# Semaphore accounting for score tiles in the general (out-of-window) cross-attention path, with an initial clear of its accumulator

A Trainium2 kernel in raw Bass, reviewed for correctness before it was run.

## The reference

~~~python
import numpy as np
import jax
import jax.numpy as jnp
def _softmax(x, axis=-1):
    return jax.nn.softmax(x, axis=axis)
def _gelu(x):
    return jax.nn.gelu(x, approximate=True)
def _silu(x):
    return jax.nn.silu(x)
def _sigmoid(x):
    return jax.nn.sigmoid(x)
def _layernorm(x, axis=-1, eps=1e-05):
    m = jnp.mean(x, axis=axis, keepdims=True)
    v = jnp.var(x, axis=axis, keepdims=True)
    return (x - m) / jnp.sqrt(v + eps)
def _scatter_add(tgt, idx, src, axis=0):
    return tgt.at[idx].add(src)
def _segment_sum(src, seg, n):
    return jax.ops.segment_sum(src, seg, n)
kernel_name = 'mk_decoder_postln_d1_seqx_r8_43f6bc'
def setup_inputs(seed: int=0):
    np.random.seed(seed)
    _w = jnp.asarray
    def _rec_inputs():
        import jax
        import jax.numpy as jnp
        _rk = jax.random.key(seed)
        x = -0.0003929 + 0.9999 * jax.random.normal(jax.random.fold_in(_rk, 1), (8, 56, 256), jnp.float32)
        _lenS = 56 - jax.random.randint(jax.random.fold_in(_rk, 7), (8,), 0, max(1, 56 // 4) + 1, jnp.int32)
        _lenS2 = 1500 - jax.random.randint(jax.random.fold_in(_rk, 8), (8,), 0, max(1, 1500 // 4) + 1, jnp.int32)
        _ctx_2048P = jax.random.normal(jax.random.fold_in(_rk, 11), (8, 16, 256), jnp.float32)
        _ctx_2048c = jax.random.dirichlet(jax.random.fold_in(_rk, 511), 0.3 * jnp.ones((16,), jnp.float32), (8, 1500))
        _ctx_2048t = jnp.einsum('bsk,bkd->bsd', _ctx_2048c, _ctx_2048P)
        _ctx_2048t = _ctx_2048t * jax.lax.rsqrt(jnp.mean(jnp.square(_ctx_2048t)) + 1e-12) * 0.953939
        ctx_2048 = -1.39393e-06 + 0.999914 * (_ctx_2048t + 0.3 * jax.random.normal(jax.random.fold_in(_rk, 611), (8, 1500, 256), jnp.float32))
        itok_BxS_0_1023 = jax.random.randint(jax.random.fold_in(_rk, 12), (8, 56), 0, 128, jnp.int32)
        return (x, ctx_2048, itok_BxS_0_1023)
    x, ctx_2048, itok_BxS_0_1023 = _rec_inputs()
    def _L0_attn_setup():
        import jax, jax.numpy as jnp
        import numpy as np
        N_HEAD = 16
        N_EMBD = 256
        HEAD_DIM = N_EMBD // N_HEAD
        key = jax.random.key(seed)
        kx, kqkv, kp = jax.random.split(key, 3)
        B, S = (2, 256)
        x = jax.random.normal(kx, (B, S, N_EMBD), dtype=jnp.float32)
        scale = 1.0 / np.sqrt(N_EMBD)
        Wqkv = jax.random.uniform(kqkv, (3 * N_EMBD, N_EMBD), dtype=jnp.float32, minval=-scale, maxval=scale)
        Wproj = jax.random.uniform(kp, (N_EMBD, N_EMBD), dtype=jnp.float32, minval=-scale, maxval=scale)
        return {'x': x, 'Wqkv': Wqkv, 'Wproj': Wproj}
    _L0_attn_all = _L0_attn_setup()
    _L0_attn_in = {k: v for k, v in _L0_attn_all.items() if k in ('Wqkv', 'Wproj')}
    del _L0_attn_all
    def _L0_xattn_setup():
        import jax, jax.numpy as jnp
        import numpy as np
        B, Lq, Lk = (2, 512, 128)
        Q_DIM, KV_DIM = (256, 256)
        H, HD = (16, 128)
        KVC, QC, R = (64, 96, 64)
        LOOKBACK = 8
        NEG = -1e+30
        def _rope(x, L):
            half = x.shape[-1] // 2
            inv_freq = 1.0 / 10000.0 ** (jnp.arange(half, dtype=jnp.float32) / half)
            ang = jnp.arange(L, dtype=jnp.float32)[:, None] * inv_freq
            cos, sin = (jnp.cos(ang), jnp.sin(ang))
            x1, x2 = (x[..., :half], x[..., half:])
            return jnp.concatenate([x1 * cos - x2 * sin, x1 * sin + x2 * cos], axis=-1)
        key = jax.random.key(seed)
        ks = jax.random.split(key, 11)
        def w(k, shape, fan_in):
            return jax.random.normal(k, shape, jnp.float32) / np.sqrt(fan_in).astype(np.float32)
        return {'q': jax.random.normal(ks[0], (B, Lq, Q_DIM), jnp.float32), 'kv': jax.random.normal(ks[1], (B, Lk, KV_DIM), jnp.float32), 'seg_id': jnp.sort(jax.random.randint(ks[2], (B, Lq), 0, Lk), axis=-1), 'W_kvc': w(ks[3], (KV_DIM, KVC), KV_DIM), 'W_dq': w(ks[4], (Q_DIM, QC), Q_DIM), 'W_uq': w(ks[5], (QC, H * HD), QC), 'W_qr': w(ks[6], (QC, H * R), QC), 'W_uk': w(ks[7], (KVC, H * HD), KVC), 'W_kr': w(ks[8], (KVC, R), KVC), 'W_uv': w(ks[9], (KVC, H * HD), KVC), 'W_o': w(ks[10], (H * HD, Q_DIM), H * HD)}
    _L0_xattn_all = _L0_xattn_setup()
    _L0_xattn_in = {k: v for k, v in _L0_xattn_all.items() if k in ('W_kvc', 'W_dq', 'W_uq', 'W_qr', 'W_uk', 'W_kr', 'W_uv', 'W_o')}
    del _L0_xattn_all
    def _L0_ffn_setup():
        import jax, jax.numpy as jnp
        import numpy as np
        EPS = 1e-08
        def _rmsnorm(x, g):
            return g * (x * jax.lax.rsqrt(jnp.mean(x * x, axis=-1, keepdims=True) + EPS))
        def _act_quant(x):
            scale = 127.0 / jnp.clip(jnp.max(jnp.abs(x), axis=-1, keepdims=True), 0.0001, None)
            y = jnp.clip(jnp.round(x * scale), -128, 127) / scale
            return x + jax.lax.stop_gradient(y - x)
        def _ternary_quant(w):
            s = jnp.mean(jnp.abs(w))
            wq = jnp.round(jnp.tanh(w / (s + EPS))) * jnp.arctanh(s)
            return w + jax.lax.stop_gradient(wq - w)
        def _linear_bit(x, w, g):
            xq = _act_quant(_rmsnorm(x, g))
            wq = _ternary_quant(w)
            return jnp.einsum('bsd,od->bso', xq, wq)
        key = jax.random.key(seed)
        k = jax.random.split(key, 4)
        B, S, D, H = (4, 256, 256, 1024)
        std_up = float(np.sqrt(2.0 / (D + H)))
        std_dn = float(np.sqrt(2.0 / (H + D)))
        return {'x': jax.random.normal(k[0], (B, S, D), dtype=jnp.float32), 'w1': jax.random.normal(k[1], (H, D), dtype=jnp.float32) * std_up, 'g1': jnp.ones((D,), dtype=jnp.float32), 'w2': jax.random.normal(k[2], (H, D), dtype=jnp.float32) * std_up, 'g2': jnp.ones((D,), dtype=jnp.float32), 'w3': jax.random.normal(k[3], (D, H), dtype=jnp.float32) * std_dn, 'g3': jnp.ones((H,), dtype=jnp.float32)}
    _L0_ffn_all = _L0_ffn_setup()
    _L0_ffn_in = {k: v for k, v in _L0_ffn_all.items() if k in ('w1', 'g1', 'w2', 'g2', 'w3', 'g3')}
    del _L0_ffn_all
    return {'x': x, 'ctx_2048': ctx_2048, 'itok_BxS_0_1023': itok_BxS_0_1023, 'L0_attn_Wqkv': _L0_attn_in['Wqkv'], 'L0_attn_Wproj': _L0_attn_in['Wproj'], 'L0_xattn_W_kvc': _L0_xattn_in['W_kvc'], 'L0_xattn_W_dq': _L0_xattn_in['W_dq'], 'L0_xattn_W_uq': _L0_xattn_in['W_uq'], 'L0_xattn_W_qr': _L0_xattn_in['W_qr'], 'L0_xattn_W_uk': _L0_xattn_in['W_uk'], 'L0_xattn_W_kr': _L0_xattn_in['W_kr'], 'L0_xattn_W_uv': _L0_xattn_in['W_uv'], 'L0_xattn_W_o': _L0_xattn_in['W_o'], 'L0_ffn_w1': _L0_ffn_in['w1'], 'L0_ffn_g1': _L0_ffn_in['g1'], 'L0_ffn_w2': _L0_ffn_in['w2'], 'L0_ffn_g2': _L0_ffn_in['g2'], 'L0_ffn_w3': _L0_ffn_in['w3'], 'L0_ffn_g3': _L0_ffn_in['g3']}
def reference(x, ctx_2048, itok_BxS_0_1023, L0_attn_Wqkv, L0_attn_Wproj, L0_xattn_W_kvc, L0_xattn_W_dq, L0_xattn_W_uq, L0_xattn_W_qr, L0_xattn_W_uk, L0_xattn_W_kr, L0_xattn_W_uv, L0_xattn_W_o, L0_ffn_w1, L0_ffn_g1, L0_ffn_w2, L0_ffn_g2, L0_ffn_w3, L0_ffn_g3):
    import jax
    import jax.numpy as jnp
    def _L0_attn_ref(x, Wqkv, Wproj):
        import jax, jax.numpy as jnp
        import numpy as np
        N_HEAD = 16
        N_EMBD = 256
        HEAD_DIM = N_EMBD // N_HEAD
        B, S, E = x.shape
        qkv = x @ Wqkv.T
        q, k, v = jnp.split(qkv, 3, axis=2)
        q = q.reshape(B, S, N_HEAD, HEAD_DIM).transpose(0, 2, 1, 3)
        k = k.reshape(B, S, N_HEAD, HEAD_DIM).transpose(0, 2, 1, 3)
        v = v.reshape(B, S, N_HEAD, HEAD_DIM).transpose(0, 2, 1, 3)
        scores = jnp.einsum('bhqd,bhkd->bhqk', q, k) / jnp.sqrt(jnp.float32(HEAD_DIM))
        causal = jnp.tril(jnp.ones((S, S), dtype=bool))
        scores = jnp.where(causal[None, None, :, :], scores, -jnp.inf)
        weights = jax.nn.softmax(scores, axis=-1)
        out = jnp.einsum('bhqk,bhkd->bhqd', weights, v)
        out = out.transpose(0, 2, 1, 3).reshape(B, S, E)
        return out @ Wproj.T
    def _L0_xattn_ref(q, kv, seg_id, W_kvc, W_dq, W_uq, W_qr, W_uk, W_kr, W_uv, W_o):
        import jax, jax.numpy as jnp
        import numpy as np
        B, Lq, Lk = (2, 512, 128)
        Q_DIM, KV_DIM = (256, 256)
        H, HD = (16, 128)
        KVC, QC, R = (64, 96, 64)
        LOOKBACK = 8
        NEG = -1e+30
        def _rope(x, L):
            half = x.shape[-1] // 2
            inv_freq = 1.0 / 10000.0 ** (jnp.arange(half, dtype=jnp.float32) / half)
            ang = jnp.arange(L, dtype=jnp.float32)[:, None] * inv_freq
            cos, sin = (jnp.cos(ang), jnp.sin(ang))
            x1, x2 = (x[..., :half], x[..., half:])
            return jnp.concatenate([x1 * cos - x2 * sin, x1 * sin + x2 * cos], axis=-1)
        b, lq, _ = q.shape
        lk = kv.shape[1]
        kv_c = kv @ W_kvc
        q_c = q @ W_dq
        q_nope = (q_c @ W_uq).reshape(b, lq, H, HD).transpose(0, 2, 1, 3)
        q_rope = (q_c @ W_qr).reshape(b, lq, H, R).transpose(0, 2, 1, 3)
        k_nope = (kv_c @ W_uk).reshape(b, lk, H, HD)
        v = (kv_c @ W_uv).reshape(b, lk, H, HD)
        k_rope = kv_c @ W_kr
        q_rope = _rope(q_rope, lq)
        k_rope = _rope(k_rope, lk)
        scale = 1.0 / np.sqrt(HD + R).astype(np.float32)
        scores = (jnp.einsum('bhqd,bkhd->bhqk', q_nope, k_nope) + jnp.einsum('bhqr,bkr->bhqk', q_rope, k_rope)) * scale
        k_ids = jnp.arange(lk)[None, None, :]
        qs = seg_id[:, :, None]
        good = (k_ids <= qs) & (k_ids >= qs - LOOKBACK)
        scores = jnp.where(good[:, None, :, :], scores, NEG)
        attn = jax.nn.softmax(scores, axis=-1)
        out = jnp.einsum('bhqk,bkhd->bqhd', attn, v).reshape(b, lq, H * HD)
        return out @ W_o
    def _L0_ffn_ref(x, w1, g1, w2, g2, w3, g3):
        import jax, jax.numpy as jnp
        import numpy as np
        EPS = 1e-08
        def _rmsnorm(x, g):
            return g * (x * jax.lax.rsqrt(jnp.mean(x * x, axis=-1, keepdims=True) + EPS))
        def _act_quant(x):
            scale = 127.0 / jnp.clip(jnp.max(jnp.abs(x), axis=-1, keepdims=True), 0.0001, None)
            y = jnp.clip(jnp.round(x * scale), -128, 127) / scale
            return x + jax.lax.stop_gradient(y - x)
        def _ternary_quant(w):
            s = jnp.mean(jnp.abs(w))
            wq = jnp.round(jnp.tanh(w / (s + EPS))) * jnp.arctanh(s)
            return w + jax.lax.stop_gradient(wq - w)
        def _linear_bit(x, w, g):
            xq = _act_quant(_rmsnorm(x, g))
            wq = _ternary_quant(w)
            return jnp.einsum('bsd,od->bso', xq, wq)
        swish = jax.nn.silu(_linear_bit(x, w1, g1))
        x_v = _linear_bit(x, w2, g2)
        h = swish * x_v
        return _linear_bit(h, w3, g3)
    x = _layernorm(x + _L0_attn_ref(x, L0_attn_Wqkv, L0_attn_Wproj), axis=-1)
    x = _layernorm(x + _L0_xattn_ref(x, ctx_2048, itok_BxS_0_1023, L0_xattn_W_kvc, L0_xattn_W_dq, L0_xattn_W_uq, L0_xattn_W_qr, L0_xattn_W_uk, L0_xattn_W_kr, L0_xattn_W_uv, L0_xattn_W_o), axis=-1)
    x = _layernorm(x + _L0_ffn_ref(x, L0_ffn_w1, L0_ffn_g1, L0_ffn_w2, L0_ffn_g2, L0_ffn_w3, L0_ffn_g3), axis=-1)
    return x
_drawn_inputs = setup_inputs
def setup_inputs(seed=0):
    import zlib
    import numpy as np
    out = dict(_drawn_inputs(seed))
    spreads = {'L0_ffn_g1': (1.0, 0.2), 'L0_ffn_g2': (1.0, 0.2), 'L0_ffn_g3': (1.0, 0.2)}
    factors = {}
    for name, (base, spread) in spreads.items():
        noise = np.random.default_rng([zlib.crc32(name.encode()), seed]).standard_normal(out[name].shape)
        drawn = base * np.exp(spread * noise) if base else spread * noise
        out[name] = jnp.asarray(drawn.astype(out[name].dtype))
    for name, factor in factors.items():
        out[name] = (out[name] * factor).astype(out[name].dtype)
    return out
~~~

## The kernel before

This version passed the check below.

Parts that the change does not touch are left out, as marked.

~~~python
from contextlib import ExitStack
import numpy as np
import concourse.bass as bass
from concourse import mybir
ALU = mybir.AluOpType
ACT = mybir.ActivationFunctionType
AXX = mybir.AxisListType.X
F32 = mybir.dt.float32
BF16 = mybir.dt.bfloat16
I32 = mybir.dt.int32
P = 128
B, S, E = 8, 56, 256
N = B * S
EC = E // P
SP = 64
RT, R = 4, 2 * S
NH, HD = 16, 16
HH = NH // 2
NG = RT * 2
VW = 2 * HD + 2
XH, XD, XC, XQ, XR = 16, 128, 64, 96, 64
XP = XH // 2
LK, LOOKBACK = 1500, 8
WIN = 128
KT, NKT = 125, 12
F = 1024
NEG = -1e30
MAGIC = 12582912.0
LN_EPS, RMS_EPS = 1e-5, 1e-8
C_ID, C_QC, C_QS, C_KC, C_KS, C_IO, C_CB = 0, 128, 184, 240, 368, 496, 624
C_END = C_CB + S
HMASK = C_END
C_ALL = HMASK + HH
def constants():
# ... lines 35 to 49 left out
    c[:, HMASK:HMASK + HH] = np.arange(P)[:, None] // HD == np.arange(HH)[None, :]
    io = np.broadcast_to(np.arange(LK, dtype=np.float32) + LOOKBACK / 2, (R, LK)).copy()
    return c, kc, ks, io
def decoder(nc, x, ctx_kv, seg, wqkv, wproj, w_kvc, w_dq, w_uq, w_qr, w_uk, w_kr, w_uv, w_o,
            w1, g1, w2, g2, w3, g3, const, kcos, ksin, kiota, out):
    with ExitStack() as stack:
        def sb(name, shape, dt=F32):
            return stack.enter_context(nc.sbuf_tensor(name, shape, dt))
        def sem(name):
            return stack.enter_context(nc.semaphore(name))
        bank = [stack.enter_context(nc.psum_tensor(f"bank{i}", [P, 512], F32)) for i in range(8)]
# ... lines 61 to 74 left out
        A = carve(lower, [("wqkv_n", 6 * E), ("wproj_n", EC * E), ("xt", EC * B * SP), ("wqkv_t", EC * 3 * E), ("wproj_t", EC * E),
# ... lines 76 to 90 left out
        C = carve(lower, [("wt", 8 * E), ("x1t", EC * N), ("qct", N), ("t2", 4 * N), ("xprob", 3 * 4 * WIN), ("xpt", 2 * 4 * R), ("ctxt", XP * N)])
# ... lines 92 to 161 left out
        FB = big[0:R, :]
# ... lines 163 to 166 left out
        D = carve(stage, [("xg", 2 * E), ("xq", 2 * E), ("xqt", 4 * R), ("hq", F), ("hqt", 4 * R), ("yout", 2 * E)])
# ... lines 168 to 183 left out
        s_krope = sem("s_krope")
        s_x1tp, s_x1t, s_qcp, s_qc = (sem(n) for n in ("s_x1tp", "s_x1t", "s_qcp", "s_qc"))
        s_bp, s_ap, s_bt, s_at2, s_qf = (sem(n) for n in ("s_bp", "s_ap", "s_bt", "s_at2", "s_qf"))
        s_flag = sem("s_flag")
        s_xs, s_xmax, s_xexp, s_xrec, s_xnorm, s_xptp, s_xpt, s_xop, s_xo = (sem(n) for n in ("s_xs", "s_xmax", "s_xexp", "s_xrec", "s_xnorm", "s_xptp", "s_xpt", "s_xop", "s_xo"))
        s_xy, s_xres = sem("s_xy"), sem("s_xres")
        s_sq, s_rr, s_xg, s_xq, s_xqp, s_xqt = (sem(n) for n in ("s_sq", "s_rr", "s_xg", "s_xq", "s_xqp", "s_xqt"))
        s_f, s_uv, s_th, s_h, s_hg, s_hsq, s_ms, s_rr3, s_hq, s_hqp, s_hqt, s_y3, s_r3, s_yo = (sem(n) for n in (
            "s_f", "s_uv", "s_th", "s_h", "s_hg", "s_hsq", "s_ms", "s_rr3", "s_hq", "s_hqp", "s_hqt", "s_y3", "s_r3", "s_yo"))
        s_out = [sem(f"s_out{i}") for i in range(2)]
        s_dve, s_pool, s_act = sem("s_dve"), sem("s_pool"), sem("s_act")
        g_q, g_kv, g_tab, g_ktp, g_kt, g_kp, g_k1, g_k2, g_k, g_sp, g_s, g_max, g_exp, g_rec, g_norm, g_pk, g_ptp, g_pt, g_op, g_acc, g_io, g_mask, g_out = (
            sem("g_" + n) for n in ("q", "kv", "tab", "ktp", "kt", "kp", "k1", "k2", "k", "sp", "s", "max", "exp", "rec",
                                    "norm", "pk", "ptp", "pt", "op", "acc", "io", "mask", "out"))
        g_sc = stage[0:R, 0:XP * LK].rearrange("p (h k) -> p h k", h=XP)
        g_qb = kv_t[:, 0, :, :].rearrange("p b k -> p (b k)")[:, 0:XH * S].rearrange("p (h r) -> p h r", h=XP)
        g_iota = C["t2"][0:R, 0:LK]
        g_msk = C["xprob"][0:R, 0:LK]
        g_kvn = kv_n[0:KT, 0, :]
        g_kvt = kv_n[:, 1, :].rearrange("p (c k) -> p c k", c=EC)[:, :, 0:KT]
        g_cos, g_sin = kv_n[:, 2, 0:KT], kv_n[:, 2, 128:128 + KT]
        g_key, g_key2 = kv_n[:, 3, 0:KT], kv_n[:, 3, 128:128 + KT]
        g_v = kv_n[0:KT, 4:7, :].rearrange("p a e -> p (a e)").rearrange("p (t c) -> p t c", c=XC)
        g_vk = kv_n[0:KT, 7, 0:XC]
        g_pk_b = kv_t[0:R, 1, :, :].rearrange("p b k -> p (b k)")[:, 0:XP * KT].rearrange("p (h k) -> p h k", h=XP)
        g_ptb = ka[0:KT, :, :].rearrange("p b k -> p (b k)")[:, 0:XP * R].rearrange("p (h k) -> p h k", h=XP)
        g_acc_b = kb[:, :, :].rearrange("p b k -> p (b k)")[:, 0:XP * S].rearrange("p (h k) -> p h k", h=XP)
        g_mx, g_sm, g_rc = fs[:, 0, 0:XP], fs[:, 1, 0:XP], fs[:, 2, 0:XP]
        block = stack.enter_context(nc.Block())
        @block.sync
        def _(sp):
            def load(dst, src, s, **kw):
                sp.dma_start(dst, src, **kw).then_inc(s, 16)
            load(xn[:, :, :], x.rearrange("(t p) e -> p t e", p=R), s_x)
            load(cst[:, :], const, s_cst)
            load(wqkv_n[:, :, :], wqkv.rearrange("(o p) e -> p o e", p=P), s_wqkv)
            load(wproj_n[:, :, :], wproj.rearrange("(o p) e -> p o e", p=P), s_wproj)
            load(uq_n, w_uq, s_uq)
            load(ukuv_n[0:XC, :], w_uk, s_ukuv)
            load(ukuv_n[XC:P, :], w_uv, s_ukuv)
            load(wqr_n[:, :, :], w_qr.rearrange("q (h r) -> q h r", h=XH), s_wqr)
            load(wk1[:, :, 0:XC], w_kvc.rearrange("(c p) k -> p c k", p=P), s_wkv)
            load(wkr[:, 0, :], w_kr, s_wkv)
            load(wkr[:, 1, 0:XR // 2], w_kr[:, XR // 2:XR], s_wkv)
            load(wkr[:, 1, XR // 2:XR], w_kr[:, 0:XR // 2], s_wkv)
            load(wdq_n[:, :, :], w_dq.rearrange("(c p) k -> p c k", p=P), s_wdq)
            load(segr[:, :], seg.rearrange("(o b) s -> o (b s)", o=1), s_seg)
            load(segi[0:S, :], seg.rearrange("b s -> s b"), s_seg, allow_slow_non_contiguous=True)
            load(segi[S:R, :], seg.rearrange("b s -> s b"), s_seg, allow_slow_non_contiguous=True)
            load(kv_n[:, :, :], ctx_kv[:, 0:WIN, :].rearrange("b k e -> k b e"), s_kv)
            load(wo_n, w_o.rearrange("(h d) e -> d h e", d=XD), s_wo)
            sp.wait_ge(s_ue, 8)
            load(wn[0][:, :, :], w1.rearrange("(o p) e -> p o e", p=P), s_w[0])
            load(wn[1][:, :, :], w2.rearrange("(o p) e -> p o e", p=P), s_w[1])
            sp.wait_ge(s_ue, 16)
            load(wn[2][:, :, :], w3.rearrange("(o p) e -> p o e", p=P), s_w[2])
            load(g12[:, 0, :], g1.rearrange("(o e) -> o e", o=1).broadcast_to([R, E]), s_g)
            load(g12[:, 1, :], g2.rearrange("(o e) -> o e", o=1).broadcast_to([R, E]), s_g)
            sp.wait_ge(s_mask, 1)
            load(g3b[:, :], g3.rearrange("(o e) -> o e", o=1).broadcast_to([R, F]), s_g)
            sp.wait_ge(s_flag, 1)
            outside = sp.value_load(flag[0:1, 0:1])
            with sp.If(outside > 0):
                sp.wait_ge(s_ue, UNITS)
                sp.wait_ge(s_qf, XP)
                sp.wait_ge(s_krope, 1)
                sp.dma_start(g_iota, kiota).then_inc(g_io, 16)
                with sp.Fori(0, B) as b:
                    with sp.Fori(0, NKT) as t:
                        it = b * NKT + t
                        sp.wait_ge(g_sp, 2 * it)
                        sp.dma_start(g_kvn, ctx_kv[bass.ds(b, 1), bass.ds(t * KT, KT), :].rearrange("b k e -> (b k) e")).then_inc(g_kv, 16)
                        sp.dma_start(g_cos, kcos[:, bass.ds(t * KT, KT)]).then_inc(g_tab, 16)
                        sp.dma_start(g_sin, ksin[:, bass.ds(t * KT, KT)]).then_inc(g_tab, 16)
            for t in range(RT):
                sp.wait_ge(s_yo, t + 1)
                sp.dma_start(out[t * R:(t + 1) * R, :], yout[:, t % 2, :]).then_inc(s_out[t % 2], 16)
            for s in s_out:
                sp.wait_ge(s, 16 * RT // 2)
        @block.tensor
        def _(pe):
            mm = nc.tensor.matmul
            def turn(dst, src, eye):
                return nc.tensor.transpose(dst, src, eye)
            def turn4(dst, blocks, eye):
                for i, src in enumerate(blocks):
                    n = src.shape[0]
                    last = turn(dst[0:src.shape[1], i * n:(i + 1) * n], src, eye[0:n, 0:n])
                return last
            def unit(u):
                o = bank[4 + u % 2]
                if u < 2:
                    pe.wait_ge(s_v, 8)
                else:
                    pe.wait_ge(s_ue, u - 1)
                if u < 4:
                    if u == 0:
                        pe.wait_ge(s_uq, 16)
                    last = turn4(o, [uq_n[:, (4 * u + i) * XD:(4 * u + i + 1) * XD] for i in range(4)], ident)
                elif u < 8:
                    if u == 4:
                        pe.wait_ge(s_ukuv, 32)
                    last = turn4(o, [ukuv_n[:, (4 * (u - 4) + i) * XD:(4 * (u - 4) + i + 1) * XD] for i in range(4)], ident)
                elif u < 10:
                    if u == 8:
                        pe.wait_ge(s_ue, 8)
                    for i in range(8):
                        h = 8 * (u - 8) + i
                        last = mm(o[0:XQ, i * XC:(i + 1) * XC], uq_t[:, h, :], ukuv_t[:, h, 0:XC], start=True, stop=True)
                elif u == 10:
                    pe.wait_ge(s_wkv, 64)
                    for c in range(EC):
                        last = turn(o[0:XC, c * P:(c + 1) * P], wk1[:, c, 0:XC], ident)
                elif u == 11:
                    pe.wait_ge(s_ue, 11)
                    for c in range(EC):
                        last = mm(o[:, c * P:(c + 1) * P], wkvct[:, c * P:(c + 1) * P],
                                  wkr[:, :, :].rearrange("k a r -> k (a r)"), start=True, stop=True)
                elif u < 16:
                    if u == 12:
                        pe.wait_ge(s_kv, 16)
                    last = turn4(o, [kv_n[:, i % B, (i // B) * P:(i // B + 1) * P] for i in range(4 * (u - 12), 4 * (u - 12) + 4)], ident)
                elif u < 20:
                    if u == 16:
                        pe.wait_ge(s_ue, 16)
                        pe.wait_ge(s_zero, 1)
                    w, h = (wk1, wk2)[(u - 16) // 2], (u - 16) % 2
                    for c in range(EC):
                        last = mm(o[:, :], w[:, c, :], kv_t[:, c, 4 * h:4 * h + 4, :].rearrange("p b k -> p (b k)"), start=(c == 0), stop=(c == EC - 1))
                elif u == 20:
                    for b in range(B):
                        for c in range(EC):
                            last = mm(o[:, b * XC:(b + 1) * XC], kv_t[:, c, b, :], wk1[:, c, 0:XC], start=(c == 0), stop=(c == EC - 1))
                elif u < 25:
                    if u == 21:
                        pe.wait_ge(s_wo, 16)
                    for i in range(4):
                        h = 4 * (u - 21) + i
                        q, k = i % 2, i // 2
                        last = mm(o[q * XC:(q + 1) * XC, k * E:(k + 1) * E], ukuv_t[:, h, XC:P], wo_n[:, h, :], start=True, stop=True)
                elif u == 25:
# ... lines 325 to 363 left out
            def scores(g):
# ... lines 365 to 373 left out
                for a in range(2):
                    rows = o[a * SP:(a + 1) * SP, 0:HH * S]
                    mm(rows, identb[0:SP, 0:SP], causal[:, :].unsqueeze(1).broadcast_to([SP, HH, S]), start=True, stop=False)
                    last = mm(rows, qt[:, hf, 2 * t + a, :], kblk[:, hf, 2 * t + a, :, :].rearrange("p h s -> p (h s)"), start=False, stop=True)
                last.then_inc(s_sc, 1)
# ... lines 379 to 452 left out
            with pe.If(outside > 0):
# ... lines 454 to 456 left out
                with pe.Fori(0, B) as b:
                    with pe.Fori(0, NKT) as t:
                        it = b * NKT + t
                        pe.wait_ge(g_kv, 16 * it + 16)
                        for c in range(EC):
                            last = turn(bank[0][:, c * P:c * P + KT], g_kvn[:, c * P:(c + 1) * P], ident[0:KT, 0:KT])
                        last.then_inc(g_ktp, 1)
                        pe.wait_ge(g_kt, it + 1)
                        for k, w in enumerate((wk1, wk2)):
                            for c in range(EC):
                                mm(bank[1][:, k * P:k * P + KT], w[:, c, :], g_kvt[:, c, :], start=(c == 0), stop=(c == EC - 1))
                        for c in range(EC):
                            last = mm(bank[1][0:KT, 2 * P:2 * P + XC], g_kvt[:, c, :], wk1[:, c, 0:XC], start=(c == 0), stop=(c == EC - 1))
                        last.then_inc(g_kp, 1)
                        pe.wait_ge(g_k, it + 1)
                        pe.wait_ge(g_q, b + 1)
                        for p in range(XP):
                            last = mm(bank[2 + p // 4][0:R, (p % 4) * KT:(p % 4 + 1) * KT], g_qb[:, p, :],
                                      g_key, start=True, stop=True)
                        last.then_inc(g_s, 1)
                    with pe.Fori(0, NKT) as t:
                        it = b * NKT + t
                        pe.wait_ge(g_pk, it + 1)
                        for p in range(XP):
                            last = turn(bank[4 + p // 4][0:KT, (p % 4) * R:(p % 4 + 1) * R], g_pk_b[:, p, :], ident[0:R, 0:R])
                        last.then_inc(g_ptp, 1)
                        pe.wait_ge(g_pt, it + 1)
                        for a in range(2):
                            last = mm(bank[6][a * XC:(a + 1) * XC, 0:XP * S], g_vk, g_ptb[:, :, a * S:(a + 1) * S], start=True, stop=True)
# ... lines 486 to 488 left out
            with pe.Else():
                def xscores(k):
# ... lines 491 to 499 left out
                    if k >= 3:
                        pe.wait_ge(s_xexp, k - 2)
                    mm(o[0:R, :], identd[:, :], xmask[:, b, :].unsqueeze(1).broadcast_to([S, 4, WIN]), start=True, stop=False)
                    for i in range(4):
                        last = mm(o[0:R, i * WIN:(i + 1) * WIN], qf[:, 4 * hf + i, b, :, :].rearrange("p q s -> p (q s)"), ka[:, b, :], start=False, stop=(i == 3))
# ... lines 505 to 520 left out
                KS = 2 * B
# ... lines 522 to 577 left out
        def _(act):
# ... lines 579 to 656 left out
            with act.If(outside > 0):
                with act.Fori(0, B) as b:
                    with act.Fori(0, NKT) as t:
                        it = b * NKT + t
                        act.wait_ge(g_ktp, it + 1)
                        copy(g_kvt, bank[0][:, 0:E].rearrange("p (c k) -> p c k", c=EC)[:, :, 0:KT]).then_inc(g_kt, 1)
                    act.wait_ge(g_max, b + 1)
                    for p in range(XP):
                        last = nc.scalar.activation(g_sc[:, p, :], g_sc[:, p, :], ACT.Exp, bias=g_mx[:, p:p + 1], accum_out=g_sm[:, p:p + 1])
                    last.then_inc(g_exp, 1)
                    with act.Fori(0, NKT) as t:
                        it = b * NKT + t
                        act.wait_ge(g_ptp, it + 1)
                        for q in range(2):
                            last = copy(g_ptb[:, 4 * q:4 * q + 4, :].rearrange("p h k -> p (h k)"), bank[4 + q][0:KT, 0:4 * R])
                        last.then_inc(g_pt, 1)
            with act.Else():
# ... lines 674 to 724 left out
        def _(v):
# ... lines 726 to 735 left out
            def layernorm(n, t, r, dst, done):
                link(nc.vector.bn_stats(stats[:, :], r))
                link(nc.vector.bn_aggr(mv[:, n, t, :], stats[:, :]))
                nc.vector.tensor_scalar(veps[:, n, t:t + 1], mv[:, n, t, 1:2], LN_EPS, None, ALU.add).then_inc(s_var, 1)
                v.wait_ge(s_rstd, RT * n + t + 1)
                nc.vector.tensor_scalar(dst, r, mv[:, n, t, 0:1], rstd[:, n, t:t + 1], ALU.subtract, ALU.mult).then_inc(done, 1)
# ... lines 742 to 750 left out
            def soft(g):
# ... lines 752 to 754 left out
                if g >= 2:
                    v.wait_ge(s_exp, g - 1)
                nc.vector.tensor_tensor(srel[:, g % 2, :, :], s, smax[:, g % 2, :].unsqueeze(2).broadcast_to([P, HH, S]), ALU.subtract).then_inc(s_sub, 1)
            def normalise(t):
                v.wait_ge(s_av, 2 * t + 2)
                o = bank[2][:, 0:HH * VW].rearrange("p (h w) -> p h w", h=HH)
                link(nc.vector.reciprocal(orec[:, :, :], o[:, :, 2 * HD:VW]))
                if t >= 2:
                    v.wait_ge(s_atp, t - 1)
                nc.vector.tensor_tensor(attn[:, t % 2, :, :].rearrange("p (h q) d -> p h q d", q=2), o[:, :, 0:2 * HD].rearrange("p h (q d) -> p h q d", q=2),
                                        orec[:, :, :].unsqueeze(3).broadcast_to([P, HH, 2, HD]), ALU.mult).then_inc(s_attn, 1)
            def attn_turned(t):
                v.wait_ge(s_atp, t + 1)
                nc.vector.tensor_copy(attnt[:, :, t * R:(t + 1) * R].rearrange("p c (a s) -> p c a s", a=2),
                                      bank[3][:, 0:E].rearrange("p (c a s) -> p c a s", c=EC, a=2)[:, :, :, 0:S]).then_inc(s_at, 1)
            def add_norm1(t):
                v.wait_ge(s_y, t + 1)
                nc.vector.tensor_tensor(res[:, t % 2, :], bank[3][0:R, E:2 * E], xn[:, t, :], ALU.add).then_inc(s_res, 1)
                v.wait_ge(s_res, t + 1)
                layernorm(0, t, res[:, t % 2, :], x1[:, t, :], s_ln)
            soft(0)
            for g in range(NG):
                if g + 1 < NG:
                    soft(g + 1)
                turned_prob(g)
                if g >= 2 and g % 2 == 0:
                    normalise(g // 2 - 1)
                    attn_turned(g // 2 - 1)
                if g >= 3 and g % 2 == 1:
                    add_norm1((g - 3) // 2)
                if g == 2:
                    v.wait_ge(s_seg, 48)
                    link(nc.vector.tensor_scalar(segc[:, :], segr[:, :], -(WIN - 1) / 2.0, None, ALU.add))
                    link(nc.vector.tensor_tensor(segc[:, :], segc[:, :], segc[:, :], ALU.mult))
                    link(nc.vector.tensor_reduce(segm[:, :], segc[:, :], AXX, ALU.max))
                    nc.vector.tensor_scalar(flag[:, :], segm[:, :], (WIN / 2.0) ** 2 - WIN / 4.0, None, ALU.is_gt).then_inc(s_flag, 1)
            normalise(RT - 1)
            attn_turned(RT - 1)
            add_norm1(RT - 1)
            v.wait_ge(s_ue, 26)
            link(nc.vector.tensor_scalar(wmean[:, :], wtot[:, :], 1.0 / (F * E), None, ALU.mult))
            link(nc.vector.tensor_scalar(weps[:, :], wmean[:, :], RMS_EPS, None, ALU.add))
            nc.vector.reciprocal(winv[:, :], weps[:, :]).then_inc(s_winv, 1)
            link(nc.vector.tensor_scalar(wone[:, 0, :], wmean[:, :], -1.0, 1.0, ALU.mult, ALU.add))
            link(nc.vector.reciprocal(wone[:, 0, :], wone[:, 0, :]))
            link(nc.vector.tensor_scalar(wone[:, 1, :], wmean[:, :], 1.0, None, ALU.add))
            nc.vector.tensor_tensor(wone[:, 1, :], wone[:, 1, :], wone[:, 0, :], ALU.mult).then_inc(s_wln, 1)
            v.wait_ge(s_x1tp, 1)
            nc.vector.tensor_copy(x1t[:, 1, :], bank[1][:, 0:N]).then_inc(s_x1t, 1)
            qcos = cst[:, C_QC:C_QC + S].unsqueeze(1).broadcast_to([P, B, S])
            qsin = cst[:, C_QS:C_QS + S].unsqueeze(1).broadcast_to([P, B, S])
            for p in range(XP):
                v.wait_ge(s_bp, p + 1)
                if p >= 2:
                    v.wait_ge(s_qf, p - 1)
                for q in range(2):
                    rows = slice(q * XR, (q + 1) * XR)
                    last = nc.vector.tensor_tensor(t2[XR:P, p % 2, :, q, :],
                                                   bank[p % 2][rows, 0:N].rearrange("p (b s) -> p b s", b=B), qsin[rows, :, :], ALU.mult)
                last.then_inc(s_bt, 1)
                for h in (2 * p, 2 * p + 1):
                    v.wait_ge(s_ap, h + 1)
                    nc.vector.tensor_tensor(qf[:, p, :, h % 2, :],
                                            bank[(2, 3, 6, 7)[h % 4]][:, 0:N].rearrange("p (b s) -> p b s", b=B), qcos, ALU.mult).then_inc(s_at2, 1)
            def add_norm2(t):
                v.wait_ge(s_xy, t + 1)
                nc.vector.tensor_tensor(res[:, t % 2, :], bank[7][0:R, 0:E], x1[:, t, :], ALU.add).then_inc(s_xres, 1)
                v.wait_ge(s_xres, t + 1)
                layernorm(1, t, res[:, t % 2, :], x2[:, t, :], s_ln)
            outside_before = steps[0]
            outside = v.value_load(flag[0:1, 0:1])
            with v.If(outside > 0):
                v.wait_ge(g_io, 16)
                v.wait_ge(s_qf, XP)
                v.wait_ge(s_segf, 1)
                v.wait_ge(s_krope, 1)
                v.wait_ge(s_ue, UNITS)
                with v.Fori(0, B) as b:
                    nc.vector.tensor_copy(g_qb, big[:, :].rearrange("p (h n) -> p h n", h=XP)[:, :, bass.ds(b * R, R)]).then_inc(g_q, 1)
                    nc.vector.tensor_scalar(g_msk, g_iota, segf[:, bass.ds(b, 1)], None, ALU.subtract).then_inc(g_mask, 1)
                    v.wait_ge(g_mask, 3 * b + 1)
                    nc.vector.tensor_tensor(g_msk, g_msk, g_msk, ALU.mult).then_inc(g_mask, 1)
                    v.wait_ge(g_mask, 3 * b + 2)
                    nc.vector.tensor_scalar(g_msk, g_msk, LOOKBACK ** 2 / 4.0, NEG, ALU.is_gt, ALU.mult).then_inc(g_mask, 1)
                    with v.Fori(0, NKT) as t:
                        it = b * NKT + t
                        v.wait_ge(g_kp, it + 1)
                        v.wait_ge(g_tab, 32 * it + 32)
                        nc.vector.tensor_tensor(g_key, bank[1][:, 0:KT], g_cos, ALU.mult).then_inc(g_k1, 1)
                        nc.vector.tensor_tensor(g_key2, bank[1][:, P:P + KT], g_sin, ALU.mult).then_inc(g_k2, 1)
                        nc.vector.tensor_copy(g_v[:, bass.ds(t, 1), :], bank[1][0:KT, 2 * P:2 * P + XC].unsqueeze(1))
                        v.wait_ge(g_k1, it + 1)
                        v.wait_ge(g_k2, it + 1)
                        nc.vector.tensor_tensor(g_key, g_key, g_key2, ALU.add).then_inc(g_k, 1)
                        v.wait_ge(g_s, it + 1)
                        v.wait_ge(g_mask, 3 * b + 3)
                        for q in range(2):
                            nc.vector.tensor_tensor(g_sc[:, 4 * q:4 * q + 4, bass.ds(t * KT, KT)], bank[2 + q][0:R, 0:4 * KT].rearrange("p (h k) -> p h k", h=4),
                                                    g_msk[:, bass.ds(t * KT, KT)].unsqueeze(1).broadcast_to([R, 4, KT]), ALU.add).then_inc(g_sp, 1)
                    v.wait_ge(g_sp, 2 * NKT * b + 2 * NKT)
                    nc.vector.tensor_reduce(g_mx, g_sc, AXX, ALU.max, negate=True).then_inc(g_max, 1)
                    v.wait_ge(g_exp, b + 1)
                    nc.vector.reciprocal(g_rc, g_sm).then_inc(g_rec, 1)
                    v.wait_ge(g_rec, b + 1)
                    nc.vector.tensor_tensor(g_sc, g_sc, g_rc.unsqueeze(2).broadcast_to([R, XP, LK]), ALU.mult).then_inc(g_norm, 1)
                    v.wait_ge(g_norm, b + 1)
                    nc.vector.memset(g_acc_b, 0.0).then_inc(g_acc, 1)
                    with v.Fori(0, NKT) as t:
                        it = b * NKT + t
                        nc.vector.tensor_copy(g_vk, g_v[:, bass.ds(t, 1), :].rearrange("p a c -> p (a c)"))
                        nc.vector.tensor_copy(g_pk_b, g_sc[:, :, bass.ds(t * KT, KT)]).then_inc(g_pk, 1)
                        v.wait_ge(g_op, it + 1)
                        v.wait_ge(g_acc, it + b + 1)
                        nc.vector.tensor_tensor(g_acc_b, g_acc_b, bank[6][:, 0:N].rearrange("p (h s) -> p h s", h=XP), ALU.add).then_inc(g_acc, 1)
                    v.wait_ge(g_acc, (NKT + 1) * b + NKT + 1)
                    nc.vector.tensor_copy(ctxt[:, :, bass.ds(b * S, S)], g_acc_b).then_inc(s_xo, 1)
                for t in range(RT):
                    add_norm2(t)
            steps[0] = outside_before
            with v.Else():
                KS = 2 * B
                def xmaxima(k):
                    v.wait_ge(s_xs, k + 1)
                    if k >= 3:
                        v.wait_ge(s_xexp, k - 2)
                    nc.vector.tensor_reduce(xmax[:, k % 3, :], bank[4 + k % 3][0:R, :].rearrange("p (h k) -> p h k", h=4), AXX, ALU.max, negate=True).then_inc(s_xmax, 1)
                def xrecip(k):
                    v.wait_ge(s_xexp, k + 1)
                    if k >= 3:
                        v.wait_ge(s_xnorm, k - 2)
                    nc.vector.reciprocal(xrec[:, k % 3, :], xsum[:, k % 3, :]).then_inc(s_xrec, 1)
                def xturned(k):
                    v.wait_ge(s_xptp, k + 1)
                    if k >= 2:
                        v.wait_ge(s_xop, k - 1)
                    nc.vector.tensor_copy(xpt[:, k % 2, :, :].rearrange("p h k -> p (h k)"), bank[k % 2][:, 0:4 * R]).then_inc(s_xpt, 1)
                for k in range(KS + 3):
                    if k < KS:
                        xmaxima(k)
                    if 1 <= k < KS + 1:
                        xrecip(k - 1)
                    if 2 <= k < KS + 2:
                        xturned(k - 2)
                    if k >= 7 and (k - 7) % 4 == 0 and (k - 7) // 4 < RT - 1:
                        add_norm2((k - 7) // 4)
                add_norm2(RT - 1)
            v.wait_ge(s_watan, 1)
            link(nc.vector.tensor_scalar(watan[:, :], wone[:, 0, :], 0.5, None, ALU.mult))
            v.wait_ge(s_g, 48)
            def quant_x(t):
                f = fs[:, t, :]
                v.wait_ge(s_ln, RT + t + 1)
                if t >= 2:
                    v.wait_ge(s_xqp, t - 1)
                link(nc.vector.tensor_tensor(xg[:, :, :], x2[:, t, :].unsqueeze(1).broadcast_to([R, 2, E]), g12[:, :, :], ALU.mult))
                nc.vector.tensor_reduce(f[:, 2:4], xg[:, :, :], AXX, ALU.max, apply_absolute_value=True).then_inc(s_xg, 1)
                v.wait_ge(s_xg, t + 1)
                v.wait_ge(s_rr, t + 1)
                link(nc.vector.tensor_scalar(f[:, 4:6], f[:, 2:4], f[:, 1:2], 1e-4, ALU.mult, ALU.max))
                link(nc.vector.reciprocal(f[:, 6:8], f[:, 4:6]))
                link(nc.vector.tensor_scalar(f[:, 8:10], f[:, 6:8], f[:, 1:2], 127.0, ALU.mult, ALU.mult))
                for g in range(2):
                    last = nc.vector.tensor_scalar(xg[:, g, :], xg[:, g, :], f[:, 8 + g:9 + g], MAGIC, ALU.mult, ALU.add)
                link(last)
                nc.vector.tensor_scalar(xq[:, t % 2, :, :], xg[:, :, :], MAGIC, None, ALU.subtract).then_inc(s_xq, 1)
                v.wait_ge(s_xq, t + 1)
                link(nc.vector.scalar_tensor_tensor(f[:, 10:12], f[:, 4:6], 1.0 / 127.0, watan[0:R, 0:2], ALU.mult, ALU.mult))
                nc.vector.tensor_scalar(f[:, 14:15], f[:, 10:11], 0.5, None, ALU.mult).then_inc(s_f, 1)
                link(nc.vector.scalar_tensor_tensor(f[:, 15:16], f[:, 10:11], 0.5, f[:, 11:12], ALU.mult, ALU.mult))
            def hidden(k):
                t, hf = k // 2, k % 2
                v.wait_ge(s_th, k + 1)
                if t >= 2:
                    v.wait_ge(s_hg, 2 * (t - 1))
                    v.wait_ge(s_hsq, 2 * (t - 1))
                link(nc.vector.scalar_tensor_tensor(th[:, k % 2, :], th[:, k % 2, :], 1.0, bank[1 + k % 2][0:R, :], ALU.add, ALU.mult))
                nc.vector.tensor_tensor(hraw[:, t % 2, hf * 512:(hf + 1) * 512], th[:, k % 2, :], bank[3 + k % 2][0:R, :], ALU.mult).then_inc(s_h, 1)
            def quant_h(t):
# ... lines 933 to 935 left out
                v.wait_ge(s_hsq, 2 * t + 2)
                link(nc.vector.tensor_tensor(f[:, 19:20], f[:, 16:17], f[:, 17:18], ALU.add))
                link(nc.vector.tensor_tensor(f[:, 20:21], f[:, 15:16], f[:, 15:16], ALU.mult))
                link(nc.vector.scalar_tensor_tensor(f[:, 19:20], f[:, 19:20], 1.0 / F, f[:, 20:21], ALU.mult, ALU.mult))
                nc.vector.tensor_scalar(f[:, 21:22], f[:, 19:20], RMS_EPS, None, ALU.add).then_inc(s_ms, 1)
                v.wait_ge(s_rr3, t + 1)
                link(nc.vector.tensor_tensor(f[:, 23:24], f[:, 22:23], f[:, 15:16], ALU.mult))
# ... lines 943 to 945 left out
                link(nc.vector.scalar_tensor_tensor(f[:, 27:28], f[:, 24:25], 1.0 / 127.0, watan[0:R, 2:3], ALU.mult, ALU.mult))
                link(nc.vector.tensor_scalar(hg[:, t % 2, :], hg[:, t % 2, :], f[:, 26:27], MAGIC, ALU.mult, ALU.add))
                if t >= 2:
                    v.wait_ge(s_hqp, t - 1)
                nc.vector.tensor_scalar(hq[:, t % 2, :], hg[:, t % 2, :], MAGIC, None, ALU.subtract).then_inc(s_hq, 1)
            def add_norm3(t):
                v.wait_ge(s_y3, t + 1)
                nc.vector.scalar_tensor_tensor(res[:, t % 2, :], bank[6 + t % 2][0:R, 0:E], fs[:, t, 27:28], x2[:, t, :], ALU.mult, ALU.add).then_inc(s_r3, 1)
                v.wait_ge(s_r3, t + 1)
                if t >= 2:
# ... lines 956 to 968 left out
        def _(g):
# ... lines 970 to 990 left out
            g.wait_ge(s_segf, 1)
            g.tensor_tensor(dist[:, :, :], cst[0:S, C_IO:C_IO + WIN].unsqueeze(1).broadcast_to([S, B, WIN]),
                            segf[0:S, :].unsqueeze(2).broadcast_to([S, B, WIN]), ALU.subtract).then_inc(s_pool, 1)
            g.wait_ge(s_pool, 5)
            g.tensor_tensor(dist[:, :, :], dist[:, :, :], dist[:, :, :], ALU.mult).then_inc(s_pool, 1)
# ... lines 996 to 1000 left out
            def round_w(v):
                g.wait_ge(s_ue, 27 + v)
                if v >= 1:
                    g.wait_ge(s_wrnd, 2 * v)
                g.tensor_scalar(wrnd[:, :], wtanh[:, v % 2, :], MAGIC, None, ALU.add).then_inc(s_wrnd, 1)
                g.wait_ge(s_wrnd, 2 * v + 1)
                j, k = v // 4, v % 4
                g.tensor_scalar(wt[j][:, :, :].rearrange("p a b -> p (a b)")[:, k * 512:(k + 1) * 512], wrnd[:, :], MAGIC, None, ALU.subtract).then_inc(s_wrnd, 1)
            g.wait_ge(s_ue, 20)
            kc = cst[:, C_KC:C_KC + WIN].unsqueeze(1).broadcast_to([P, B, WIN])
            ks = cst[:, C_KS:C_KS + WIN].unsqueeze(1).broadcast_to([P, B, WIN])
            g.tensor_tensor(ka[:, :, :], ka[:, :, :], kc, ALU.mult).then_inc(s_pool, 1)
            g.tensor_tensor(kb[:, :, :], kb[:, :, :], ks, ALU.mult).then_inc(s_pool, 1)
            g.wait_ge(s_pool, 8)
            g.tensor_tensor(ka[:, :, :], ka[:, :, :], kb[:, :, :], ALU.add).then_inc(s_krope, 1)
            for t in range(RT):
                root(0, t)
# ... lines 1018 to 1020 left out
            for p in range(XP):
                g.wait_ge(s_bt, p + 1)
                g.wait_ge(s_at2, 2 * p + 2)
                both = qf[XR:P, p, :, :, :].rearrange("p b q s -> p (b q s)")
                g.tensor_tensor(both, both, t2[XR:P, p % 2, :, :, :].rearrange("p b q s -> p (b q s)"), ALU.add).then_inc(s_qf, 1)
            g.wait_ge(s_qf, XP)
            g.wait_ge(s_flag, 1)
# ... lines 1028 to 1031 left out
            with g.Else():
                for k in range(2 * B):
                    g.wait_ge(s_xrec, k + 1)
                    g.tensor_tensor(xprob[:, k % 3, :, :], xprob[:, k % 3, :, :], xrec[:, k % 3, :].unsqueeze(2).broadcast_to([R, 4, WIN]), ALU.mult).then_inc(s_xnorm, 1)
                    if k >= 6 and (k - 6) % 4 == 0 and k < 2 * B:
                        root(1, (k - 6) // 4)
                root(1, RT - 1)
            def rms_x(t):
                f = fs[:, t, :]
                g.wait_ge(s_sq, t + 1)
                g.tensor_scalar(f[:, 12:13], f[:, 0:1], 1.0 / E, RMS_EPS, ALU.mult, ALU.add).then_inc(s_pool, 1)
                g.wait_ge(s_pool, 9 + t)
                g.tensor_tensor(f[:, 1:2], f[:, 12:13], mhalf[:, :], ALU.pow).then_inc(s_rr, 1)
# ... lines 1045 to 1060 left out
UNITS = 38
SPREAD = [0, 5, 10, 15, 20, 24, 25, 25, 25]
def kernel(x, ctx_2048, itok_BxS_0_1023, L0_attn_Wqkv, L0_attn_Wproj, L0_xattn_W_kvc, L0_xattn_W_dq, L0_xattn_W_uq,
# ... lines 1064 to 1077 left out
    for name, a in named.items():
        a = np.ascontiguousarray(a)
        arrays[f"in_{name}"] = a
        args.append(nc.dram_tensor(f"in_{name}", a.shape, mybir.dt.from_np(a.dtype), kind="ExternalInput").ap())
    args.append(nc.dram_tensor("out_y", (N, E), F32, kind="ExternalOutput").ap())
# ... lines 1083 to 1086 left out
~~~

## The change

The out-of-window path of the cross-attention counts finished score tiles with `g_sp`. The change makes that count one per key tile instead of one per half tile, by attaching the increment to the second of the two mask-add instructions. A clear of the accumulator `g_acc_b` ahead of the batch loop supplies the first count, so the sync engine's table and context loads begin only once the vector engine has entered the path. The waits on the sync and vector engines are rewritten to the new numbering.

~~~diff
--- before.py
+++ after.py
@@ -250,9 +250,9 @@
                 sp.dma_start(g_iota, kiota).then_inc(g_io, 16)
                 with sp.Fori(0, B) as b:
                     with sp.Fori(0, NKT) as t:
                         it = b * NKT + t
-                        sp.wait_ge(g_sp, 2 * it)
+                        sp.wait_ge(g_sp, it + 1)
                         sp.dma_start(g_kvn, ctx_kv[bass.ds(b, 1), bass.ds(t * KT, KT), :].rearrange("b k e -> (b k) e")).then_inc(g_kv, 16)
                         sp.dma_start(g_cos, kcos[:, bass.ds(t * KT, KT)]).then_inc(g_tab, 16)
                         sp.dma_start(g_sin, ksin[:, bass.ds(t * KT, KT)]).then_inc(g_tab, 16)
             for t in range(RT):
@@ -828,8 +828,9 @@
                 v.wait_ge(s_qf, XP)
                 v.wait_ge(s_segf, 1)
                 v.wait_ge(s_krope, 1)
                 v.wait_ge(s_ue, UNITS)
+                nc.vector.memset(g_acc_b, 0.0).then_inc(g_sp, 1)
                 with v.Fori(0, B) as b:
                     nc.vector.tensor_copy(g_qb, big[:, :].rearrange("p (h n) -> p h n", h=XP)[:, :, bass.ds(b * R, R)]).then_inc(g_q, 1)
                     nc.vector.tensor_scalar(g_msk, g_iota, segf[:, bass.ds(b, 1)], None, ALU.subtract).then_inc(g_mask, 1)
                     v.wait_ge(g_mask, 3 * b + 1)
@@ -848,11 +849,12 @@
                         nc.vector.tensor_tensor(g_key, g_key, g_key2, ALU.add).then_inc(g_k, 1)
                         v.wait_ge(g_s, it + 1)
                         v.wait_ge(g_mask, 3 * b + 3)
                         for q in range(2):
-                            nc.vector.tensor_tensor(g_sc[:, 4 * q:4 * q + 4, bass.ds(t * KT, KT)], bank[2 + q][0:R, 0:4 * KT].rearrange("p (h k) -> p h k", h=4),
-                                                    g_msk[:, bass.ds(t * KT, KT)].unsqueeze(1).broadcast_to([R, 4, KT]), ALU.add).then_inc(g_sp, 1)
-                    v.wait_ge(g_sp, 2 * NKT * b + 2 * NKT)
+                            last = nc.vector.tensor_tensor(g_sc[:, 4 * q:4 * q + 4, bass.ds(t * KT, KT)], bank[2 + q][0:R, 0:4 * KT].rearrange("p (h k) -> p h k", h=4),
+                                                    g_msk[:, bass.ds(t * KT, KT)].unsqueeze(1).broadcast_to([R, 4, KT]), ALU.add)
+                        last.then_inc(g_sp, 1)
+                    v.wait_ge(g_sp, NKT * b + NKT + 1)
                     nc.vector.tensor_reduce(g_mx, g_sc, AXX, ALU.max, negate=True).then_inc(g_max, 1)
                     v.wait_ge(g_exp, b + 1)
                     nc.vector.reciprocal(g_rc, g_sm).then_inc(g_rec, 1)
                     v.wait_ge(g_rec, b + 1)
~~~

## The check

The check is the build for the chip, then a run in the instruction-level simulator with its race detector on. The run must end, and the outputs must be finite and agree with the reference within bounds. The ways it can end:

A. it passes
B. a data race: two accesses to the same memory (SBUF, PSUM or DRAM) that nothing orders, a PSUM bank conflict among them
C. a semaphore race: a wait that different increments can meet, or an increment or clear that is not ordered with a wait and can change what the wait sees
D. deadlock or hang: instructions wait on each other for ever, whether the build finds the cycle, the simulator stops, or the run times out
E. NaN or inf turns up in an output or on the way
F. wrong values: finite, but they differ from the reference by more than the check allows
G. a read of memory that was never written or still holds another tile's data, or an access out of bounds
H. the build refuses the kernel: no space, an operand or instruction that the hardware rules do not allow, or a check of the builder such as low-precision accumulation
I. the chip stops the program with an error

## The review, before the run

**Is the changed code reached?** All edits sit under `If(outside > 0)`. The flag is `(seg - 63.5)^2` maximised, compared with `(WIN / 2.0) ** 2 - WIN / 4.0` = 4096 - 32 = 4064. The reference draws ids from 0 to 127, so the largest value is 63.5² = 4032.25 and the flag is 0. With these inputs every engine takes `Else`, which never touches `g_sp`. The new code must still build, and it is traced below as if it ran.

**Counts on `g_sp`.** The memset gives 1. Each of the 96 trips gives 1 through `last.then_inc(g_sp, 1)`.
- Sync waits for `it + 1`. At `it = 0` this is the memset alone; at `it = 5` it is the memset plus trips 0 to 4. That is the old meaning of `2 * it`, with the memset added.
- Vector waits for `NKT * b + NKT + 1`. For b = 0 this is 13 = 1 + 12; for b = 7 it is 97 = 1 + 96. Both are exact.
- Only the vector engine increments, so the counts arrive in one order. No other visible line waits on `g_sp`.

**Deadlock at the new first wait.** Vector issues the memset after `g_io`, `s_qf`, `s_segf`, `s_krope` and `s_ue`. Sync issues the `g_iota` DMA that raises `g_io` before it enters its loop, so there is no cycle. Within a trip the chain is `g_kv` → `g_ktp` → `g_kt` → `g_kp` → `g_k` → `g_s` → `g_sp`, and only then the next loads.

**The half tile without its own increment.** The q = 0 add writes `g_sc[:, 0:4]` and signals nothing. The later `tensor_reduce` over `g_sc` relies on the q = 1 increment covering it. Vector instructions complete in order, and the passing version already depends on this. `quant_x` links only the last of two `tensor_scalar` writes to `xg` before reading both. The `t2` pair signals only its second write through `s_bt`. The pattern is therefore accepted for a reader on the same engine and on another.

**Reuse of `g_kvn`, `g_cos`, `g_sin`.** They are overwritten after the q = 1 add of the previous trip. That add follows the PE's transposes (through `g_ktp`, `g_kt`, `g_kp`) and the vector's own multiplies. Safe.

**Banks 2 and 3.** PE rewrites them after `g_k` of the next trip. Vector issues that increment after both adds of the trip before. PE never waited on `g_sp` here, so nothing is lost.

**`g_msk`.** It is rewritten at the next batch, after the vector's wait on the batch total, which covers both adds. Safe.

**The new memset on `g_acc_b`, a view of `kb`.** Pool's `ka + kb` reads `kb` and raises `s_krope`, and vector waits for it; Pool's later reads of the same bytes, in `round_w`, come before the adds that raise `s_qf`, and vector waits for that too. The scalar engine's writes belong to the units covered by `s_ue`. The second memset, inside the batch, follows a `g_sp` wait that includes the first. The extra clear is redundant for values, because each batch clears again before it accumulates.

**Semaphore hygiene.** Sync's wait cannot be met early, because trip `it` cannot finish before sync issues its loads. `g_tab` and `g_kv` are unchanged, and the next DMAs are still gated by the finished trip.

**Build.** The `it + 1` and `NKT * b + NKT + 1` forms match register expressions already used in waits. The memset operand is one already cleared in the loop. Rebinding `last` is harmless, and `steps[0]` is not involved because no `link` was added.

**Numerics.** No arithmetic changes in either branch.

The place that deserves least trust is the unsignalled q = 0 add before the maximum. It rests on in-order completion, which the accepted `xg` and `t2` code also needs, and the given ids do not reach it.

Chances: A 95%, B 1.5%, C 1%, D 1%, E 0.2%, F 0.5%, G 0.2%, H 0.5%, I 0.1%.

Forecast: A

## The result

The version passed the check.

## Which parts matter

Each of these was run through the same check:

- the change without its part at lines 254 to 254 (from `sp.wait_ge(g_sp, 2 * it)`) of the kernel before: passed the check
- the change without its part at lines 832 to 832 (from `with v.Fori(0, B) as b:`) of the kernel before: passed the check
- the change without its part at lines 852 to 854 (from `nc.vector.tensor_tensor(g_sc[:, 4 * q:4 * q + 4, bass.ds(t * KT, KT)],`) of the kernel before: passed the check

## Why

The version passes because the check never executes the edited lines, and what it does execute has not changed.

**Which branch runs.** The flag compares the largest `(seg - 63.5)²` with `(WIN / 2.0) ** 2 - WIN / 4.0`, which is 4096 - 32 = 4064. The reference draws ids from 0 to 127, so the largest value is 63.5² = 4032.25 and the flag is 0. The edits all lie under `If(outside > 0)`, so `g_sp` is never raised or awaited in this run.

**The partial runs agree.** All three passed, yet by count each would be broken if the branch ran.
- Without the line 254 part, sync keeps `sp.wait_ge(g_sp, 2 * it)` while the vector engine gives one count per trip plus one. At `it = 2` sync needs 4. The memset and trips 0 and 1 give 3. In code order sync's wait precedes the third trip's loads; vector's next increment comes after its wait on `g_kp`, which depends on those loads. Sync would wait for vector and vector, through PE, for sync.
- Without the line 832 part, there is no memset to give the first count. Sync needs 1 at `it = 0`, and every other increment follows loads that sync has not issued. That also stops.
- Without the lines 852 to 854 part, each trip gives two counts while sync needs `it + 1`. At `it = 2` the needed 3 is met by the memset and both adds of trip 0. Sync could then reload `g_kvn`, `g_cos` and `g_sin` while trip 1 still uses them.

Two of the three would hang and the third would leave the loads unordered. Their passing is strong evidence that the branch is not taken.

**Whether the whole change would hold if reached (not run).** By count it does.
- The memset gives 1 and `last.then_inc(g_sp, 1)` gives 1 per trip. At trip `it`, sync's `it + 1` means the memset and all earlier trips.
- Vector's `NKT * b + NKT + 1` is 13 for b = 0 and 97 for b = 7, exactly what has been given by then.
- Vector's memset comes after `v.wait_ge(g_io, 16)`. Sync issues the `g_iota` load before its first `g_sp` wait, so the two do not wait on each other.
- `g_acc_b` is a view of `kb`. Pool's `ka + kb` raises `s_krope`, and vector waits for it before the memset; Pool's later reads of the same bytes, in `round_w`, come before the adds that raise `s_qf`, and vector waits for that too.
- The q = 0 add has no increment of its own. It relies on the q = 1 add, later in the same engine's order, finishing after it. The PSUM page of the Trainium skill calls the vector queue strict FIFO, and the executed code in `quant_x` and in the `t2` pair signals only the last of two writes.

**What the evidence does not settle.** No run shown takes the general branch, so neither its values nor its freedom from races has been tested by these results. Some lines of that branch on the tensor and pool engines are left out above.

## On a chip

With these ids a chip run would also take the `Else` branch, so neither kind of run would exercise the new `g_sp` counts; this rests on the code. If other ids reached the branch, the unsignalled q = 0 add would be the place to test: the VectorE page of the Trainium skill reports stale same-engine reads when no semaphore separates two consecutive Vector instructions, and says that a semaphore or one intervening Vector instruction removed them. Here the q = 1 add and the wait on its increment stand between the q = 0 add and the maximum, but this code was not run on silicon.

## The review in hindsight

The review was right, and its first step decided it. It compared the flag's threshold of 4064 with the largest possible 4032.25 and concluded that "With these inputs every engine takes `Else`". The three partial runs bear this out, because each would hang or lose its ordering if the branch ran and each still passed.

The counts were worked out correctly: 13 and 97 for vector, and one memset count plus the finished trips for sync. The start-up order through `g_io` was also closed with lines of code.

One statement goes further than the printed code. "PE never waited on `g_sp` here" is said without reserve, while a few lines of the tensor engine's part of this branch are left out; the earlier "No other visible line" is the accurate form.

The review marked the unsignalled q = 0 add as the place of least trust and noted that the given ids do not reach it. That fits the result, which neither confirms nor refutes the add.

## What to carry to other kernels

When an edit lies inside a branch chosen at run time, work out from the input ranges whether the check enters it before counting anything. A pass on an untaken branch says nothing about its semaphores: here, partial versions that by count would hang or lose their ordering passed as well. When an increment is moved or its step changed, recount every wait on that semaphore together, because here leaving out any one of the edited parts makes the counts wrong.
